# A change to a kernel

A Trainium2 kernel in raw Bass. Each change is traced through the code before it is run; then its result is given, and at the end why.

## The inputs

From the reference program:

~~~python
kernel_name = 'mk_conv_attn_hybrid_d2_conv_nhwc256_r2_33e697'
~~~

The reference program's inputs, by name, type and shape:

~~~text
x: float32 [4, 32, 32, 128]
L0_conv_W_up: float32 [512, 128]
L0_conv_conv_w: float32 [256, 1, 4]
L0_conv_conv_b: float32 [256]
L0_conv_Wq: float32 [64, 4, 4]
L0_conv_Wk: float32 [64, 4, 4]
L0_conv_Wv: float32 [64, 4, 4]
L0_conv_W_i: float32 [8, 768]
L0_conv_b_i: float32 [8]
L0_conv_W_f: float32 [8, 768]
L0_conv_b_f: float32 [8]
L0_conv_norm_w: float32 [256]
L0_conv_skip: float32 [256]
L0_conv_W_down: float32 [128, 256]
L1_attn_fc_w: float32 [128, 128]
L1_attn_fc_b: float32 [128]
L1_attn_score_w: float32 [128]
L1_ffn_Wr: float32 [128, 8]
L1_ffn_br: float32 [8]
L1_ffn_ln_g: float32 [8, 128]
L1_ffn_ln_b: float32 [8, 128]
L1_ffn_W1: float32 [8, 128, 512]
L1_ffn_b1: float32 [8, 512]
L1_ffn_W2: float32 [8, 512, 128]
L1_ffn_b2: float32 [8, 128]
~~~

## The kernel

This version passes the check below. Parts that the changes do not touch are left out, as marked.

~~~python
from contextlib import ExitStack
import concourse.bass as bass
from concourse import mybir
ALU = mybir.AluOpType
ACT = mybir.ActivationFunctionType
AX = mybir.AxisListType
F32 = mybir.dt.float32
BF16 = mybir.dt.bfloat16
I32 = mybir.dt.int32
U32 = mybir.dt.uint32
P = 128
B = 4
C = 128
S = 1024
T = S // P
N = B * P
TOK = B * S
INNER = 256
HALVES = INNER // P
NH = 8
DH = INNER // NH
HPH = NH // HALVES
DE = DH + 1
BH = B * NH
# ... lines 25 to 43 left out
def bc(ap, axis, n):
    shape = list(ap.shape)
    shape.insert(axis, n)
    return ap.unsqueeze(axis).broadcast_to(shape)
class Ring:
# ... lines 49 to 51 left out
    ORDER = ([(n, "next") for n in NEXT_X]
             + [(n, "late") for n in ("y0", "y1", "down0", "down1", "hnT", "fc", "score")]
             + [("z0", "now"), ("z1", "now")] + [(n, "next") for n in NEXT_K]
             + [("tT", "late"), ("logit", "late")] + [(n, "next") for n in NEXT_U] + [("count", "late")])
# ... lines 56 to 61 stand in the diff
        self.base["end"] = self.base["last"] + len(self.names["last"])
        assert prologue % 2 == 0 and len(self.names["first"]) % 2 == 0 and self.per % 2 == 0
    def pick(self, *stages):
        return [n for n, stage in self.ORDER if stage in stages]
    def use(self, t, name):
        kind = {0: "first", T - 1: "last", T: "end"}.get(t, "middle") if isinstance(t, int) else "middle"
        n = self.base[kind] + self.names[kind].index(name)
        return n % 2, (n // 2 + (t - 1) * (self.per // 2) if kind == "middle" else n // 2)
def block_kernel(nc, a, out):
    ctx = ExitStack()
    with ctx:
# ... lines 73 to 77 left out
        def sem(name):
            if name not in sems:
                sems[name] = ctx.enter_context(nc.semaphore(name))
            return sems[name]
        xs = nc.dram_tensor("expert_rows", [E * REGION + ROWS, XW], F32).ap()
        y2 = nc.dram_tensor("expert_out", [2 * TOK, C], F32).ap()
# ... lines 84 to 90 left out
        before = sb("before", [P, P], BF16)
        ones_b = sb("ones_b", [P, P], BF16)
        headmask = sb("headmask", [P, HPH, DE])
        pick = sb("pick", [96, NH, B], BF16)
        neghead = sb("neghead", [96, NH], BF16)
# ... lines 96 to 103 left out
        hsum = sb("hsum", [96, NH], BF16)
# ... lines 105 to 111 left out
        wgT = sb("wgT", [P, 6, 2 * NH])
        kg = sb("kg", [P, HALVES, P + 2 * NH])
        mg = sb("mg", [P, HALVES, 2 * NH])
# ... lines 115 to 129 left out
        x_tok = sb("x_tok", [P, B, T, C])
        xT = sb("xT", [C, B, S])
# ... lines 132 to 142 left out
        qT = sb("qT", [P, HALVES, B, P])
        qpT = sb("qpT", [P, HALVES, B, P])
        kT = sb("kT", [P, HALVES, B, P])
        ktok = sb("ktok", [P, B, INNER])
        vext = sb("vext", [P, B, NH, DE])
        vs = sb("vs", [P, B, NH, DE])
        gates = sb("gates", [P, 2, B, NH])
# ... lines 150 to 163 left out
        gtok = sb("gtok", [P, 2, B, NH])
# ... lines 165 to 167 left out
        KV = sb("KV", [P, HALVES * B, HPH * DE])
        KVm = sb("KVm", [P, HALVES * B, HPH * DE])
# ... lines 170 to 176 left out
        hn = sb("hn", [P, B, NH, DH])
# ... lines 178 to 229 left out
        def over(buf, lo, *shape):
            flat = buf[:] if len(buf.shape) == 2 else buf[:].rearrange(
                {3: "p a b -> p (a b)", 4: "p a b c -> p (a b c)", 5: "p a b c d -> p (a b c d)"}[len(buf.shape)])
            n = 1
            for d in shape[1:]:
                n *= d
            v = flat[0:shape[0], lo:lo + n]
            if len(shape) == 3:
                return v.rearrange("p (a b) -> p a b", a=shape[1])
            if len(shape) == 4:
                return v.rearrange("p (a b c) -> p a b c", a=shape[1], b=shape[2])
            return v
        wup_n = over(hn, 0, P, 4, C)
        wdn_n = over(hn, 4 * C, C, INNER)
        fcw_n = over(hn, 4 * C + INNER, C, C)
        bdT = over(dd, 0, P, 3, HALVES, P)
        wg_n = over(dsq, 0, 2 * NH, 3 * INNER)
        lngb_n = over(dsq, 3 * INNER, 2 * E, C)
        b1n = over(xrow, 0, E, F)
        bparts = over(xrow.bitcast(BF16), 2 * F, E, 3, C)
        past = over(qT, 0, 1, MOE_TILES, E)
        ina = over(kT, 0, 1, MOE_TILES, E)
        rowt = over(cacc, 0, 1, MOE_TILES, E)
        xin = [over(vs, 0, P, 4, SUBS, XW), over(vext, 0, P, 4, SUBS, XW)]
        hidT = [over(sz, 0, P, FK, ROWS), over(sx, 0, P, FK, ROWS)]
        yout = over(yT, 0, P, OUTS, SUBS, C)
# ... lines 256 to 263 stand in the diff
        pO = [pb(f"pO{i}", [P, 512]) for i in range(2)]
        PRO = ([f"x{i}" for i in range(8)] + ["wup", "wdn", "fcw", "bd0", "bd1", "gate", "lnT"]
               + ["gmean", "gvar", "geffx", "geffm"] + ["b1"]
               + Ring.NEXT_X + Ring.NEXT_K + Ring.NEXT_U)
        ring = Ring(len(PRO))
        def use(t, name):
            if t is None:
                n = PRO.index(name)
                return n % 2, n // 2
            return ring.use(t, name)
        def claim(eng, t, name):
            bank, n = use(t, name)
            if not (isinstance(n, int) and n == 0):
                eng.wait_ge(sem(f"general{bank}_read"), n)
            return pG[bank], sem(f"general{bank}_written")
        def arrived(eng, t, name):
            bank, n = use(t, name)
            eng.wait_ge(sem(f"general{bank}_written"), n + 1)
            return pG[bank], sem(f"general{bank}_read")
# ... lines 283 to 285 left out
        def wait_apart(eng, semaphore, value):
            eng.wait_ge(semaphore, value)
            if not isinstance(value, int):
# ... lines 289 to 298 left out
        def _(sp):
            for b in range(B):
                for h in range(2):
                    sp.dma_start(x_tok[:, b, 4 * h:4 * h + 4, :],
                                 x_d[b, 512 * h:512 * h + 512, :].rearrange("(t p) c -> p t c", p=P)
                                 ).then_inc(sem(f"x_loaded{b}{h}"), 16)
            with nc.allow_non_contiguous_dma(reason="small weights, once"):
# ... lines 306 to 318 left out
                ] + [(bif[NH * b:NH * b + NH, k:k + 1], g(("L0_conv_b_i", "L0_conv_b_f")[k], "(h a) -> h a", a=1))
                     for b in range(B) for k in range(2)]:
                    sp.dma_start(dst, src).then_inc(sem("vectors_loaded"), 16)
            sp.dma_start(w1[:, :, :], a["L1_ffn_W1"].rearrange("e d f -> d e f")).then_inc(sem("w1_loaded"), 16)
            for e in range(E):
                sp.dma_start(w2[:, e, :, :], a["L1_ffn_W2"][e].rearrange("(k p) d -> p k d", p=P)
                             ).then_inc(sem("w2_loaded"), 16)
            sp.wait_ge(sem("bparts_made"), 1)
            for k in range(3):
                sp.dma_start(b2p[k:k + 1, :, :], bparts[:, k:k + 1, :]).then_inc(sem("b2p_made"), 16)
            sp.wait_ge(sem("tails_known"), 1)
            sp.wait_ge(sem("pool_tables_made"), 1)
            for e in range(E):
                row = sp.value_load(tailrow[0:1, e:e + 1], min_val=0, max_val=E * REGION - ROWS)
                sp.dma_start(xs[bass.ds(row, ROWS), :].rearrange("(j p) c -> p j c", p=P), bc(tail[:, :], 1, SUBS)
                             ).then_inc(sem("tails_written"), 16)
            sp.dma_start(xs[E * REGION:E * REGION + ROWS, :].rearrange("(j p) c -> p j c", p=P),
                         bc(tail[:, :], 1, SUBS)).then_inc(sem("tails_written"), 16)
            sp.wait_ge(sem("tails_written"), 16 * (E + 1))
            for k in range(2):
                for b in range(B):
                    sp.wait_ge(sem(f"scattered{k}{b}"), 16 * T)
            sp.wait_ge(sem("table_made"), 1)
            def load(i, u):
                row = sp.value_load(firstrow[0:1, bass.ds(i, 1)], min_val=0, max_val=E * REGION)
                sp.dma_start(xin[u // 4][:, u % 4], xs[bass.ds(row, ROWS), :].rearrange("(j p) c -> p j c", p=P)
# ... lines 345 to 347 left out
            with sp.Fori(1, ROUNDS) as r:
                for u in range(UNROLL):
                    sp.wait_ge(sem(f"y_sent{u}"), 16 * SUBS * r)
                    load(r * UNROLL + u, u)
# ... lines 352 to 361 stand in the diff
                for dst, src in [
                    (wup_n[:, :, :], g("L0_conv_W_up", "(o p) c -> p o c", p=P)),
                    (wdn_n[:, :], g("L0_conv_W_down")),
                    (fcw_n[:, :], g("L1_attn_fc_w")),
# ... lines 366 to 368 left out
                    (wg_n[0:NH, :], g("L0_conv_W_i")),
                    (wg_n[NH:2 * NH, :], g("L0_conv_W_f")),
                ]:
                    act.dma_start(dst, src).then_inc(sem("matrices_loaded"), 16)
            for i in range(8):
                bank, read = arrived(act, None, f"x{i}")
                nc.scalar.activation(xT[:, i // 2, 512 * (i % 2):512 * (i % 2) + 512], bank[:, :],
                                     ACT.Copy).then_inc(read, 1)
            bank, read = arrived(act, None, "wup")
            nc.scalar.activation(wupT[:, :, :].rearrange("p o c -> p (o c)"), bank[:, :], ACT.Copy).then_inc(read, 1)
            bank, read = arrived(act, None, "wdn")
            nc.scalar.activation(wdnT[:, :, :].rearrange("p o c -> p (o c)"), bank[:, 0:256],
                                 ACT.Copy).then_inc(read, 1)
            bank, read = arrived(act, None, "fcw")
# ... lines 383 to 392 left out
            def xm_copy(t, src):
                for f in range(HALVES):
                    bank, read = arrived(act, src, f"xm{f}")
# ... lines 396 to 398 left out
            def qkv(t, src):
                for b in range(B):
                    bank, read = arrived(act, src, f"k{b}")
                    if b == 0 and not (isinstance(t, int) and t == 0):
                        act.wait_ge(sem("state_summed"), t)
                    nc.scalar.activation(ktok[:, b, :].rearrange("p (f c) -> p f c", f=2),
# ... lines 405 to 409 left out
                    bank, read = arrived(act, src, f"v{b}")
                    nc.scalar.activation(vext[:, b, :, 0:DH], bank[:, 0:INNER].rearrange("p (h d) -> p h d", h=NH),
                                         ACT.Copy).then_inc(read, 1)
            def qkv2(t, src):
                bank, read = arrived(act, src, "gateT")
# ... lines 415 to 424 left out
                for n, (name, dst) in enumerate([("q0", qT[:, 0]), ("q1", qT[:, 1]), ("kT0", kT[:, 0]), ("kT1", kT[:, 1])]):
                    bank, read = arrived(act, src, name)
                    nc.scalar.activation(dst.rearrange("p b i -> p (b i)"), bank[:, :], ACT.Copy,
                                         scale=DH ** -0.5 if n < 2 else 1.0).then_inc(read, 1)
            def qkv3(t, src):
# ... lines 430 to 437 left out
                bank, read = arrived(act, src, "gtok")
                if not (isinstance(t, int) and t == 0):
                    act.wait_ge(sem("norm_taken"), 2 * t)
                nc.scalar.activation(gtok[:, 0].rearrange("p b h -> p (b h)"), bank[:, 0:BH],
                                     ACT.Copy).then_inc(sem("gscale_ready"), 1)
                nc.scalar.activation(gtok[:, 1].rearrange("p b h -> p (b h)"), bank[:, BH:2 * BH],
                                     ACT.Copy).then_inc(read, 1)
            def exps(t, h):
                act.wait_ge(sem("exponents_ready"), NH * t + h + 1)
                if not (isinstance(t, int) and t == 0 and h < 2):
                    act.wait_ge(sem("weighted"), NH * t + h - 1)
                nc.scalar.activation(D[:, h % 2].rearrange("p b i -> p (b i)"), pA[h % 2][:, :], ACT.Exp
                                     ).then_inc(sem("decay_ready"), 1)
            def out_copy(t, f):
                act.wait_ge(sem("half_ready"), 2 * t + f + 1)
                if not (isinstance(t, int) and t == 0):
# ... lines 454 to 457 left out
            def attn1(t, s):
                bank, read = arrived(act, t, "hnT")
                nc.scalar.activation(hnmT[:, :, :].rearrange("p b i -> p (b i)"), bank[:, :], ACT.Copy
                                     ).then_inc(read, 1)
            def attn1b(t, s):
                bank, read = arrived(act, t, "fc")
# ... lines 464 to 468 left out
            def attn3(t, s):
                bank, read = arrived(act, t, "tT")
                nc.scalar.activation(xtT[:, :, :].rearrange("p b i -> p (b i)"), bank[:, :], ACT.Copy
                                     ).then_inc(read, 1)
            def attn4(t, s):
                act.wait_ge(sem("pex_ready"), s + 1)
                nc.scalar.activation(pex[:, :, :], pex[:, :, :], ACT.Exp).then_inc(sem("pex_exp"), 1)
# ... lines 476 to 481 left out
            def silu_z(t):
                for f in range(HALVES):
                    bank, read = arrived(act, t, f"z{f}")
                    nc.scalar.activation(sz[:, f].rearrange("p b i -> p (b i)"), bank[:, :], ACT.Silu
                                         ).then_inc(read, 1)
            def step(t):
                first, last = (isinstance(t, int) and t == 0), (isinstance(t, int) and t == T - 1)
# ... lines 489 to 497 left out
                if not first:
                    attn1(t, t - 1)
                exps(t, 6)
                if not first:
# ... lines 502 to 507 left out
                if not first:
# ... lines 509 to 513 left out
                if not first:
# ... lines 515 to 542 left out
            for t in range(T):
                act.wait_ge(sem("sum_done"), t + 1)
                act.dma_start(out_d[:, t * P:(t + 1) * P, :].rearrange("b p c -> p b c"),
                              x_tok[:, :, t, :]).then_inc(sem("stored"), 16)
            act.wait_ge(sem("stored"), 16 * T)
        @block.tensor
        def _(pe):
# ... lines 550 to 562 left out
            bank, written = claim(pe, None, "wdn")
# ... lines 564 to 566 left out
            bank, written = claim(pe, None, "fcw")
            tr(bank[:, 0:C], fcw_n[:, :], ident[:, :]).then_inc(written, 1)
            pe.wait_ge(sem("bdT_made"), 6)
            for f in range(HALVES):
                bank, written = claim(pe, None, f"bd{f}")
# ... lines 572 to 574 left out
            bank, written = claim(pe, None, "gate")
# ... lines 576 to 578 left out
            bank, written = claim(pe, None, "lnT")
            pe.wait_ge(sem("vectors_loaded"), 16 * 20)
            tr(bank[:, 0:2 * E], lngb_n[:, :], ident[0:16, 0:16]).then_inc(written, 1)
            bank, written = claim(pe, None, "gmean")
            pe.wait_ge(sem("gstats_done"), B)
            mm(bank[:, 0:B], avg4[:, :], gmv[:, :, 0], start=True, stop=True).then_inc(written, 1)
            bank, written = claim(pe, None, "gvar")
            pe.wait_ge(sem("gvar_in"), 1)
            mm(bank[:, 0:B], avg4[:, :], gv[:, :], start=True, stop=True).then_inc(written, 1)
            bank, written = claim(pe, None, "geffx")
            taken(pe, None, "gate")
# ... lines 590 to 593 left out
            bank, written = claim(pe, None, "geffm")
# ... lines 595 to 597 left out
            bank, written = claim(pe, None, "b1")
# ... lines 599 to 601 left out
            def up(t, src, lo, names):
                for f in range(HALVES):
                    bank, written = claim(pe, src, names[f])
                    if isinstance(t, int):
                        rhs = xT[:, :, P * t:P * t + P]
                    else:
                        rhs = xT[:, :, bass.ds(t * P, P)]
                    mm(bank[:, :], wupT[:, lo + f, :], rhs, start=True, stop=True).then_inc(written, 1)
            def qkv(t, src):
# ... lines 611 to 613 left out
                for b in range(B):
                    bank, written = claim(pe, src, f"k{b}")
# ... lines 616 to 622 left out
                    bank, written = claim(pe, src, f"v{b}")
# ... lines 624 to 626 left out
            def qkv2(t, src):
                bank, written = claim(pe, src, "gateT")
# ... lines 629 to 631 left out
                for w, names in ((0, ("q0", "q1")), (1, ("kT0", "kT1"))):
                    for f in range(HALVES):
                        bank, written = claim(pe, src, names[f])
                        mm(bank[:, :], bd[:, w, f, :], xact[:, f].rearrange("p b i -> p (b i)"),
                           start=True, stop=True).then_inc(written, 1)
            def qkv3(t, src):
                for f in range(HALVES):
                    bank, written = claim(pe, src, f"uq{f}")
# ... lines 640 to 643 left out
                bank, written = claim(pe, src, "gtok")
# ... lines 645 to 648 left out
            def head(t, h):
                f, q = h // HPH, DH * (h % HPH)
                if not (isinstance(t, int) and t == 0 and h < 2):
                    pe.wait_ge(sem("decay_ready"), NH * t + h - 1)
                A = pA[h % 2]
                mm(A[:, :], parts[:, 0, :], bc(pick[:, h, :], 2, P), start=True, stop=False)
# ... lines 655 to 657 left out
                if not (isinstance(t, int) and t == 0 and h < 2):
                    pe.wait_ge(sem("weighted"), NH * t + h - 1)
                for b in range(B):
                    last = mm(pS[h % 2][:, P * b:P * b + P], kT[q:q + DH, f, b, :], qT[q:q + DH, f, b, :],
                              start=True, stop=True)
                last.then_inc(sem("scores_ready"), 1)
            def from_state(t, f):
                if not (isinstance(t, int) and t == 0 and f == 0):
                    pe.wait_ge(sem("half_copied"), 4 * t + 2 * f)
                for b in range(B):
                    mm(pO[b // 2][:, (b % 2) * HPH * DE:(b % 2 + 1) * HPH * DE], qpT[:, f, b, :],
                       KVm[:, f * B + b, :], start=(b % 2 == 0), stop=False, skip_group_check=True)
            def values(t, h):
                pe.wait_ge(sem("weighted"), NH * t + h + 1)
# ... lines 672 to 677 left out
            def state(t):
                pe.wait_ge(sem("vs_ready"), t + 1)
                for b in range(B):
                    bank = (pA + pS)[b]
                    for f in range(HALVES):
                        last = mm(bank[:, f * HPH * DE:(f + 1) * HPH * DE], ktok[:, b, P * f:P * f + P],
                                  vs[:, b, HPH * f:HPH * f + HPH, :].rearrange("p h d -> p (h d)"),
                                  start=True, stop=True)
                last.then_inc(sem("state_summed"), 1)
            def attn1(t, s):
                bank, written = claim(pe, t, "hnT")
                pe.wait_ge(sem("h1_ready"), B * s + B)
                for b in range(B):
                    last = tr(bank[:, P * b:P * b + P], hnm[:, b, :], ident[:, :])
                last.then_inc(written, 1)
            def attn1b(t, s):
                bank, written = claim(pe, t, "fc")
# ... lines 695 to 697 left out
            def attn2(t, s):
                bank, written = claim(pe, t, "score")
                taken(pe, t, "fc")
# ... lines 701 to 703 left out
            def attn3(t, s):
                bank, written = claim(pe, t, "tT")
# ... lines 706 to 708 left out
                last.then_inc(written, 1)
            def attn3b(t, s):
                bank, written = claim(pe, t, "logit")
                taken(pe, t, "tT")
# ... lines 713 to 720 stand in the diff
                for b in range(B):
                    for b2 in range(b + 1, B):
                        mm(bank[:, E * b2:E * b2 + E], ones_b[:, :], selb[:, b, :], start=False, stop=False,
                           skip_group_check=True)
                    last = mm(bank[:, B * E:B * E + E], ones_b[:, :], selb[:, b, :], start=False, stop=(b == B - 1),
                              skip_group_check=True)
                last.then_inc(written, 1)
            def turn_heads(t, s):
                for f in range(HALVES):
                    bank, written = claim(pe, t, f"y{f}")
                    pe.wait_ge(sem("hn_ready"), 2 * s + f + 1)
                    for b in range(B):
                        last = tr(bank[:, P * b:P * b + P],
                                  hn[:, b, HPH * f:HPH * f + HPH, :].rearrange("p h d -> p (h d)"), ident[:, :])
                    last.then_inc(written, 1)
            def down(t, s):
                for k in range(2):
                    bank, written = claim(pe, t, f"down{k}")
# ... lines 739 to 751 left out
            def begin(t):
                pe.wait_ge(sem("parts_ready"), t + 1)
                if not (isinstance(t, int) and t == 0):
                    pe.wait_ge(sem("state_taken"), HALVES * B * t)
                head(t, 0)
            def step(t):
                first, last = (isinstance(t, int) and t == 0), (isinstance(t, int) and t == T - 1)
                if first:
# ... lines 760 to 764 left out
                pe.wait_ge(sem("state_ready"), t + 1)
# ... lines 766 to 769 left out
                if not first:
# ... lines 771 to 773 left out
                if not first:
# ... lines 775 to 780 left out
                if not first:
                    attn1(t, t - 1)
                head(t, 6)
                values(t, 5)
                if not first:
                    attn1b(t, t - 1)
                head(t, 7)
                values(t, 6)
                if not first:
# ... lines 790 to 798 stand in the diff
                    attn3(t, t - 1)
                    attn3b(t, t - 1)
                if not last:
# ... lines 802 to 814 stand in the diff
            attn4(T, T - 1)
            def turn_in(r, u):
                pe.wait_ge(sem(f"rows_loaded{u}"), 16 * (r + 1))
                if not (isinstance(r, int) and r == 0 and u < 2):
# ... lines 819 to 822 left out
            def hidden(r, u):
                i = UNROLL * r + u
                pe.wait_ge(sem("inputs_ready"), i + 1)
                if not (isinstance(r, int) and r == 0 and u < 2):
# ... lines 827 to 833 left out
            def result(r, u):
                i = UNROLL * r + u
                pe.wait_ge(sem("gelu_done"), i + 1)
                if not (isinstance(r, int) and r == 0 and u < 2):
# ... lines 838 to 845 left out
            def round_(r, more):
                for u in range(UNROLL):
# ... lines 848 to 854 left out
                    elif not (isinstance(r, int) and r == 0):
# ... lines 856 to 864 left out
        def _(dve):
# ... lines 866 to 874 left out
            chain(v.memset(KV[:, :, :], 0.0))
            chain(v.memset(mhalf[:, :], -0.5))
            chain(v.memset(eones[:, :], 1.0))
            v.memset(KVm[:, :, :], 0.0).then_inc(sem("state_ready"), 1)
            for i in range(8):
                bank, n = use(None, f"x{i}")
                dve.wait_ge(sem(f"general{bank}_read"), n + 1)
                v.bn_stats(gst[:, i // 2, i % 2, :], xT[:, i // 2, 512 * (i % 2):512 * (i % 2) + 512]
# ... lines 883 to 888 left out
            for w in range(3):
                for f in range(HALVES):
                    v.tensor_tensor(bdT[:, w, f, :].rearrange("p (n d) -> p n d", d=4),
                                    block4[:, :].rearrange("p (n d) -> p n d", d=4),
                                    bc(wqkv_n[:, w, f, :], 1, 32), ALU.mult).then_inc(sem("bdT_made"), 1)
            for f in range(HALVES):
                bank, read = arrived(dve, None, f"bd{f}")
                v.tensor_copy(bd[:, :, f, :], bank[:, 0:3 * P].rearrange("p (w c) -> p w c", w=3)).then_inc(read, 1)
            bank, read = arrived(dve, None, "gate")
            v.tensor_copy(wgT[:, :, :].rearrange("p j g -> p (j g)"), bank[:, 0:96]).then_inc(read, 1)
            bank, read = arrived(dve, None, "lnT")
            v.tensor_copy(lngbT[:, :], bank[:, 0:2 * E]).then_inc(read, 1)
            bank, read = arrived(dve, None, "gmean")
# ... lines 902 to 906 left out
            bank, read = arrived(dve, None, "gvar")
            v.tensor_scalar(gr[:, :], bank[:, 0:B], GN_EPS, None, ALU.add).then_inc(read, 1)
            dve.wait_ge(sem("gr_done"), 1)
            for b in range(B):
                v.tensor_scalar(xT[:, b, :], xT[:, b, :], gm[:, b:b + 1], gr[:, b:b + 1], ALU.subtract, ALU.mult
                                ).then_inc(sem("xn_ready"), 1)
            bank, read = arrived(dve, None, "geffx")
            chain(v.tensor_copy(kg[:, 0, P:P + 16], bank[:, 0:16]))
            v.tensor_copy(kg[:, 1, 0:16], bank[:, 16:32]).then_inc(read, 1)
            bank, read = arrived(dve, None, "geffm")
# ... lines 917 to 922 left out
            bank, read = arrived(dve, None, "b1")
# ... lines 924 to 930 left out
            def halo(t, f):
                if isinstance(t, int) and t == 0:
# ... lines 933 to 945 left out
            def gate(t, src):
                taken(dve, src, "gateT")
                if isinstance(t, int) and t == 0:
                    v.memset(rcar[:, 0:1], NEG).then_inc(sem("gate_chain"), 1)
                else:
                    v.tensor_copy(rcar[:, 0:1], gc[:, 1, P - 1:P]).then_inc(sem("gate_chain"), 1)
                v.tensor_scalar(fmin[:, :], gpre[:, 1, :], 0.0, None, ALU.min
                                ).then_inc(sem("gate_chain"), 1)
                dve.wait_ge(sem("fln_done"), t + 1)
                dve.wait_ge(sem("gate_chain"), 10 * t + 2)
                v.tensor_tensor_scan(lc[:, :], fmin[:, :], fabs[:, :], lcar[:, 0:1], ALU.add, ALU.subtract
                                     ).then_inc(sem("gate_chain"), 1)
                dve.wait_ge(sem("gate_chain"), 10 * t + 3)
                v.tensor_copy(lcar[:, :], lc[:, P - 1:P]).then_inc(sem("gate_chain"), 1)
                v.tensor_tensor(gc[:, 0, :], gpre[:, 0, :], lc[:, :], ALU.subtract).then_inc(sem("g_done"), 1)
                dve.wait_ge(sem("g_done"), t + 1)
                dve.wait_ge(sem("gate_chain"), 10 * t + 4)
                v.tensor_tensor_scan(gc[:, 1, :], gc[:, 0, :], gc[:, 0, :], rcar[:, 0:1], ALU.max, ALU.max
                                     ).then_inc(sem("c_ready"), 1)
                dve.wait_ge(sem("c_ready"), t + 1)
                v.tensor_scalar(rcar[:, 1:2], gc[:, 1, P - 1:P], -1.0, None, ALU.mult).then_inc(sem("r_end_ready"), 1)
                v.tensor_tensor(fmin[:, :], lc[:, :], gc[:, 1, :], ALU.add).then_inc(sem("m_ready"), 1)
                v.tensor_copy(parts[0:BH], gc[:, :, :]).then_inc(sem("gate_chain"), 1)
                dve.wait_ge(sem("gate_chain"), 10 * t + 5)
                v.tensor_tensor(r1[:, :, :], gc[:, :, :], parts[0:BH], ALU.subtract).then_inc(sem("gate_chain"), 1)
                dve.wait_ge(sem("gate_chain"), 10 * t + 6)
                v.tensor_copy(parts[BH:2 * BH], r1[:, :, :]).then_inc(sem("gate_chain"), 1)
                v.tensor_copy(gmid[:, :, :], r1[:, :, :]).then_inc(sem("gate_chain"), 1)
                dve.wait_ge(sem("gate_chain"), 10 * t + 8)
                v.tensor_tensor(r2[:, :, :], r1[:, :, :], gmid[:, :, :], ALU.subtract).then_inc(sem("gate_chain"), 1)
                dve.wait_ge(sem("gate_chain"), 10 * t + 9)
                v.tensor_copy(parts[2 * BH:3 * BH], r2[:, :, :]).then_inc(sem("gate_chain"), 1)
                dve.wait_ge(sem("gate_chain"), 10 * t + 10)
                v.tensor_tensor(cexp[:, :, :], bc(parts[:, 1, :], 1, B), bc(ofbatch[:, :], 2, P), ALU.mult
                                ).then_inc(sem("parts_ready"), 1)
            def qprime(t, src):
                for f in range(HALVES):
                    bank, read = arrived(dve, src, f"uq{f}")
                    taken(dve, src, f"q{f}")
                    v.tensor_tensor(qpT[:, f].rearrange("p b i -> p (b i)"), qT[:, f].rearrange("p b i -> p (b i)"),
                                    bank[:, :], ALU.mult).then_inc(sem("qp_ready"), 1)
                    v.tensor_copy(decay[:, f, :], bank[:, :].rearrange("p (b i) -> p b i", b=B)[:, :, P - 1]
                                  ).then_inc(read, 1)
            def weigh(t, h):
                dve.wait_ge(sem("decay_ready"), NH * t + h + 1)
                dve.wait_ge(sem("scores_ready"), NH * t + h + 1)
                v.tensor_tensor(PT[:, h % 2].rearrange("p b i -> p (b i)"), pS[h % 2][:, :],
                                D[:, h % 2].rearrange("p b i -> p (b i)"), ALU.mult).then_inc(sem("weighted"), 1)
            def new_state(t):
                dve.wait_ge(sem("state_summed"), t + 1)
                for b in range(B):
                    for f in range(HALVES):
                        v.scalar_tensor_tensor(KV[:, f * B + b, :], KV[:, f * B + b, :], decay[:, f, b:b + 1],
                                               (pA + pS)[b][:, f * HPH * DE:(f + 1) * HPH * DE],
                                               ALU.mult, ALU.add).then_inc(sem("state_taken"), 1)
            def norm_a(t, f):
# ... lines 1002 to 1015 left out
                v.tensor_tensor(dd[:, f].rearrange("p b h d -> p (b h) d"), num.rearrange("p b h d -> p (b h) d"),
                                bc(mu[:, f].rearrange("p b h -> p (b h)"), 2, DH), ALU.subtract
                                ).then_inc(sem("norm_read"), 1)
            def norm_b(t, f):
                dve.wait_ge(sem("dsq_done"), 2 * t + f + 1)
                v.tensor_reduce(var[:, f], dsq[:, f], AX.X, ALU.add).then_inc(sem("norm_chain"), 1)
                dve.wait_ge(sem("norm_chain"), 8 * (2 * t + f) + 6)
                v.tensor_tensor(var[:, f], var[:, f], rr[:, f], ALU.mult).then_inc(sem("norm_chain"), 1)
                dve.wait_ge(sem("norm_chain"), 8 * (2 * t + f) + 7)
                v.tensor_tensor(var[:, f], var[:, f], rr[:, f], ALU.mult).then_inc(sem("norm_chain"), 1)
                dve.wait_ge(sem("norm_chain"), 8 * (2 * t + f) + 8)
                v.tensor_scalar(var[:, f], var[:, f], 1.0 / DH, LN_EPS, ALU.mult, ALU.add).then_inc(sem("var_c"), 1)
            def norm2(t, f):
# ... lines 1029 to 1031 left out
                v.tensor_tensor(hn[:, :, HPH * f:HPH * f + HPH, :], dd[:, f], bc(rr[:, f], 3, DH), ALU.mult
                                ).then_inc(sem("hn_ready"), 1)
            def gated(t, s, f):
                bank, read = arrived(dve, t, f"y{f}")
# ... lines 1036 to 1041 left out
            def row(t, b):
                if isinstance(t, int):
                    return x_tok[:, b, t, :]
                return x_tok[:, b, bass.ds(t, 1), :].rearrange("p a c -> p (a c)")
            def xtok(t, k):
                if isinstance(t, int):
                    return x_tok[:, 2 * k:2 * k + 2, t, :]
                return x_tok[:, 2 * k:2 * k + 2, bass.ds(t, 1), :].rearrange("p b a c -> p b (a c)")
            def residual(t, s):
                for k in range(2):
                    bank, read = arrived(dve, t, f"down{k}")
                    v.tensor_tensor(x1[:, 2 * k:2 * k + 2, :], xtok(s, k), bank[:, 0:2 * C].rearrange(
                        "p (b c) -> p b c", b=2), ALU.add).then_inc(read, 1)
                taken(dve, t, "down0")
                taken(dve, t, "down1")
                for b in range(B):
                    v.bn_stats(st1[:, b, :], x1[:, b, :]).then_inc(sem("residual_chain"), 1)
                for b in range(B):
                    wait_apart(dve, sem("residual_chain"), 2 * B * s + b + 1)
                    v.bn_aggr(mv1[:, b, :], st1[:, b, :]).then_inc(sem("residual_chain"), 1)
                dve.wait_ge(sem("residual_chain"), 2 * B * s + 2 * B)
                v.tensor_scalar(rs1[:, :], mv1[:, :, 1], LN_EPS, None, ALU.add).then_inc(sem("var1_ready"), 1)
            def attn1(t, s):
                dve.wait_ge(sem("rs1_ready"), s + 1)
                for b in range(B):
                    v.tensor_scalar(hnm[:, b, :], x1[:, b, :], mv1[:, b, 0:1], rs1[:, b:b + 1], ALU.subtract,
                                    ALU.mult).then_inc(sem("h1_ready"), 1)
            def attn2(t, s):
                bank, read = arrived(dve, t, "score")
# ... lines 1071 to 1075 left out
                v.tensor_tensor(wat[:, :, :], bc(esc[:, :], 1, B), bc(emax[:, :], 2, B), ALU.subtract
# ... lines 1077 to 1079 left out
            def attn3(t, s):
# ... lines 1081 to 1087 left out
                v.tensor_tensor(wat[:, :, :], wat[:, :, :], bc(wsum[:, :], 2, B), ALU.mult).then_inc(sem("softmax_chain"), 1)
# ... lines 1089 to 1104 left out
            def attn4(t, s):
                dve.wait_ge(sem("rs3_ready"), s + 1)
                for b in range(B):
                    v.tensor_scalar(xt[:, b, :], row(s, b), mv3[:, b, 0:1], rs3[:, b:b + 1], ALU.subtract,
                                    ALU.mult).then_inc(sem("xt_ready"), 1)
                v.tensor_tensor(v2[:, :], rs3[:, :], rs3[:, :], ALU.mult).then_inc(sem("variance_chain"), 1)
                dve.wait_ge(sem("variance_chain"), 2 * s + 1)
                v.tensor_tensor(v2[:, :], v2[:, :], mv3[:, :, 1], ALU.mult).then_inc(sem("variance_chain"), 1)
                dve.wait_ge(sem("variance_chain"), 2 * s + 2)
                v.tensor_scalar(v2[:, :], v2[:, :], LN_EPS, None, ALU.add).then_inc(sem("v2_ready"), 1)
            def attn5(t, s):
                bank, read = arrived(dve, t, "logit")
                v.tensor_tensor(lg[:, :, :], bank[:, 0:B * E].rearrange("p (b e) -> p b e", b=B), bc(brb[:, :], 1, B),
                                ALU.add).then_inc(read, 1)
                taken(dve, t, "logit")
                v.tensor_reduce(lmax[:, :], lg[:, :, :], AX.X, ALU.max).then_inc(sem("rank_chain"), 1)
                other = bc(lg[:, :, :], 2, E)
                own = bc(lg[:, :, :], 3, E)
                v.tensor_tensor(cmp[:, :, :, :], other, own, ALU.is_gt).then_inc(sem("rank_chain"), 1)
                v.tensor_tensor(ceq[:, :, :, :], other, own, ALU.is_equal).then_inc(sem("rank_chain"), 1)
                dve.wait_ge(sem("rank_chain"), 6 * s + 1)
                v.tensor_tensor(pex[:, :, :], lg[:, :, :], bc(lmax[:, :], 2, E), ALU.subtract
                                ).then_inc(sem("pex_ready"), 1)
                dve.wait_ge(sem("rank_chain"), 6 * s + 3)
                v.tensor_tensor(ceq[:, :, :, :].rearrange("p b e f -> p b (e f)"),
                                ceq[:, :, :, :].rearrange("p b e f -> p b (e f)"),
                                bc(lower8[:, :, :].rearrange("p e f -> p (e f)"), 1, B), ALU.mult
                                ).then_inc(sem("rank_chain"), 1)
                dve.wait_ge(sem("rank_chain"), 6 * s + 4)
                v.tensor_tensor(cmp[:, :, :, :], cmp[:, :, :, :], ceq[:, :, :, :], ALU.add).then_inc(sem("rank_chain"), 1)
                dve.wait_ge(sem("rank_chain"), 6 * s + 5)
                v.tensor_reduce(rank[:, :, :], cmp[:, :, :, :], AX.X, ALU.add).then_inc(sem("rank_chain"), 1)
                dve.wait_ge(sem("rank_chain"), 6 * s + 6)
# ... lines 1138 to 1145 stand in the diff
                v.tensor_tensor(offs[:, :], offs[:, :], bank[:, B * E:B * E + E], ALU.add).then_inc(read, 1)
                dve.wait_ge(sem("pex_exp"), s + 1)
                dve.wait_ge(sem("oh_done"), 2 * s + 2)
                v.tensor_tensor(tmpk[:, :, :, :].rearrange("p k b e -> p k (b e)"),
                                oh[:, :, :, :].rearrange("p k b e -> p k (b e)"),
                                bc(pex[:, :, :].rearrange("p b e -> p (b e)"), 1, 2), ALU.mult
# ... lines 1152 to 1158 left out
                if not (isinstance(s, int) and s == 0):
# ... lines 1160 to 1163 left out
                v.tensor_tensor(xrow[:, :, :, C].rearrange("p b k -> p k b"), wk[:, :, :], bc(wks[:, :], 1, 2),
# ... lines 1165 to 1169 left out
                for b in range(B):
                    v.tensor_scalar(xrow[:, b, :, 0:C], bc(xt[:, b, :], 1, 2), rs4[:, b:b + 1], None, ALU.mult
                                    ).then_inc(sem("row_part"), 1)
                v.tensor_tensor(tmpk[:, :, :, :].rearrange("p k b e -> p k (b e)"),
                                oh[:, :, :, :].rearrange("p k b e -> p k (b e)"),
                                bc(pos[:, :, :].rearrange("p b e -> p (b e)"), 1, 2), ALU.mult
# ... lines 1176 to 1186 left out
            gate(0, None)
            qprime(0, None)
            dve.wait_ge(sem("b2p_made"), 48)
            chain(v.tensor_copy(offs[:, :], region0[:, :]))
            def step(t):
                first, last = (isinstance(t, int) and t == 0), (isinstance(t, int) and t == T - 1)
                weigh(t, 0)
                if not first:
                    norm2(t - 1, 0)
                    norm2(t - 1, 1)
                weigh(t, 1)
                weigh(t, 2)
                if not first:
# ... lines 1200 to 1234 stand in the diff
            between(dve, step)
            for f in range(HALVES):
                norm2(T - 1, f)
            for f in range(HALVES):
# ... lines 1239 to 1244 stand in the diff
            attn5(T, T - 1)
            attn6(T, T - 1)
            taken(dve, T, "count")
            chain(v.tensor_copy(tailrow[:, :], offs[0:1, :]))
# ... lines 1249 to 1255 left out
            tile_i = bc(til[:, :], 2, E)
            chain(v.tensor_tensor(past[:, :, :], bc(tend[:, :], 1, MOE_TILES), tile_i, ALU.is_le))
# ... lines 1258 to 1260 left out
            chain(v.tensor_tensor(ina[:, :, :], bc(tbeg[:, :], 1, MOE_TILES), tile_i, ALU.is_le))
            chain(v.tensor_tensor(ina[:, :, :], ina[:, :, :], past[:, :, :], ALU.subtract))
            chain(v.tensor_tensor(rowt[:, :, :], tile_i, bc(tbeg[:, :], 1, MOE_TILES), ALU.subtract))
            chain(v.tensor_scalar(rowt[:, :, :], rowt[:, :, :], float(ROWS), None, ALU.mult))
            chain(v.tensor_tensor(rowt[:, :, :], rowt[:, :, :], bc(region0[0:1, :], 1, MOE_TILES), ALU.add))
# ... lines 1266 to 1282 left out
            def y_out(r, u):
                i = UNROLL * r + u
                dve.wait_ge(sem("result_ready"), i + 1)
                if not (isinstance(r, int) and r == 0 and u < OUTS):
# ... lines 1287 to 1291 left out
            def round_(r, more):
                packed = dve.value_load(ahead[0:1, bass.ds(r, 1)], min_val=0, max_val=E ** UNROLL - 1)
                for u in range(UNROLL):
# ... lines 1295 to 1301 left out
                    elif not (isinstance(r, int) and r == 0):
# ... lines 1303 to 1305 left out
            chain(v.tensor_tensor(digits[:, :, :], shifted, bc(power[:, :], 1, ROUNDS), ALU.mult))
# ... lines 1307 to 1313 left out
            round_(0, True)
            with dve.Fori(1, ROUNDS - 1) as r:
                round_(r, True)
# ... lines 1317 to 1327 stand in the diff
            g = nc.gpsimd
            made = [0]
            def chain(ins):
                made[0] += 1
# ... lines 1332 to 1348 left out
            chain(g.memset(headmask[:, :, :], 1.0))
            hm = headmask[:, :, :]
# ... lines 1351 to 1353 left out
            for k in range(3):
                chain(select(pick[BH * k:BH * k + BH, :, :], [[1, NH], [NH, B]], ALU.not_equal, 1.0, 0, -1))
            chain(g.memset(spread[:, :, :, :, :], 0.0))
            for f in range(HALVES):
                chain(select(spread[:, f], [[NH, B], [1, HPH], [0, DH]], ALU.not_equal, 1.0, HPH * f, -1))
# ... lines 1359 to 1363 left out
            for h in range(2, NH):
# ... lines 1365 to 1383 left out
            def values_scaled(t):
                w = gtok[:, 0].rearrange("p b h -> p (b h)")
                g.tensor_tensor(vs[:, :, :, :].rearrange("p b h d -> p (b h) d"),
                                vext[:, :, :, :].rearrange("p b h d -> p (b h) d"), bc(w, 2, DE), ALU.mult
                                ).then_inc(sem("vs_ready"), 1)
# ... lines 1389 to 1392 left out
            def rsqrt(ap, n, ready, count, done):
                pool.wait_ge(sem(ready), count)
                g.tensor_tensor(ap, ap, mhalf[:, 0:n], ALU.pow).then_inc(sem(done), 1)
            def scatter(s):
                wait_apart(pool, sem("slots_ready"), s + 1)
                wait_apart(pool, sem("row_part"), (2 + B) * (s + 1))
                for k in range(2):
                    for b in range(B):
                        g.indirect_dma_start(
                            xs, bass.IndirectOffsetOnAxis(slot[:, k, b:b + 1].bitcast(U32), 0), xrow[:, b, k, :], None
                        ).then_inc(sem(f"scattered{k}{b}"), 16)
            def late(s):
                rsqrt(rs3[:, :], B, "var3_ready", s + 1, "rs3_ready")
            def late2(s):
                pool.wait_ge(sem("v2_ready"), s + 1)
                g.tensor_tensor(rs4[:, :], v2[:, :], mhalf[:, 0:B], ALU.pow).then_inc(sem("rs4_ready"), 1)
            def head_rstd(t, f):
                rsqrt(var[:, f].rearrange("p b h -> p (b h)"), B * HPH, "var_c", 2 * t + f + 1, "rstd_ready")
# ... lines 1411 to 1419 stand in the diff
                for f in range(HALVES):
                    g.tensor_scalar(sx[:, f], xact[:, f], vecs[:, 2, f:f + 1], 0.0, ALU.mult, ALU.add
                                    ).then_inc(sem("sx_ready" if f else "sx_half"), 1)
                if not first:
# ... lines 1424 to 1442 stand in the diff
            def send(r, u):
                wait_apart(pool, sem("y_weighted"), UNROLL * r + u + 1)
                for j in range(SUBS):
                    g.indirect_dma_start(
                        y2, bass.IndirectOffsetOnAxis(xin[u // 4][:, u % 4, j, C + 1:C + 2].bitcast(U32), 0),
# ... lines 1448 to 1473 left out
~~~

## The check

Each version is built for the chip and then run in the instruction-level simulator with its race detector on. The run must end, and the outputs must be finite and agree with the reference within bounds. A version can fail by a data race, a semaphore race, a deadlock, NaN or inf, wrong values, a read of memory that it has not written, or a refusal by the build. The simulator fills memory that was never written with NaN and refuses most reads of bytes that still belong to an earlier tile.

## Change 1, to the kernel above

~~~diff
--- before.py
+++ after.py
@@ -56,6 +56,8 @@
     def __init__(self, prologue):
         self.names = {"first": self.pick("now", "next"), "middle": self.pick("now", "next", "late"),
                       "last": self.pick("now", "late"), "end": self.pick("late")}
+        self.names["last"].remove("count")
+        self.names["end"].insert(self.names["end"].index("fc") + 1, "count_before")
         self.per = len(self.names["middle"])
         self.base = {"first": prologue, "middle": prologue + len(self.names["first"])}
         self.base["last"] = self.base["middle"] + (T - 2) * self.per
@@ -256,8 +258,9 @@
         xeT = over(osb, 0, C, WBUFS, ROWS)
         w1f = [over(buf, F * i, C, F) for buf in (D, xact) for i in range(2)]
         w2f = [over(buf, F * i, P, FK * C) for buf in (PT, qpT) for i in range(2)]
-        ya = over(xT, 0, P, 4, 2 * B * C)
-        ya = ya.rearrange("p i (g c) -> p i g c", c=C)
+        ya = [over(xT, 2 * B * C * i, P, 2 * B * C) for i in range(4)]
+        ya += [over(buf, 0, P, 2 * B * C) for buf in (kT, qT, hn, ktok)]
+        ya = [buf.rearrange("p (g c) -> p g c", c=C) for buf in ya]
         pG = [pb(f"pG{i}", [P, 512]) for i in range(2)]
         pA = [pb(f"pA{i}", [P, 512]) for i in range(2)]
         pS = [pb(f"pS{i}", [P, 512]) for i in range(2)]
@@ -352,10 +355,8 @@
             for u in range(UNROLL):
                 sp.wait_ge(sem(f"y_sent{u}"), 16 * SUBS * ROUNDS)
             for t in range(T):
-                if t >= 4:
-                    sp.wait_ge(sem("sum_done"), t - 3)
-                sp.dma_start(ya[:, t % 4], y2.rearrange("(kb t p) c -> t p kb c", kb=2 * B, p=P)[t]
-                             ).then_inc(sem(f"y_loaded{t % 4}"), 16)
+                sp.dma_start(ya[t], y2.rearrange("(kb t p) c -> t p kb c", kb=2 * B, p=P)[t]
+                             ).then_inc(sem(f"y_loaded{t}"), 16)
         @block.scalar
         def _(act):
             with nc.allow_non_contiguous_dma(reason="small weights, once"):
@@ -713,8 +714,8 @@
                 for b in range(B):
                     last = mm(bank[:, E * b:E * b + E], xtT[:, b, :], wr[:, :], start=True, stop=True)
                 last.then_inc(written, 1)
-            def attn4(t, s):
-                bank, written = claim(pe, t, "count")
+            def attn4(t, s, name="count"):
+                bank, written = claim(pe, t, name)
                 pe.wait_ge(sem("sel_ready"), s + 1)
                 mm(bank[:, 0:B * E], before[:, :], selb[:, :, :].rearrange("p b e -> p (b e)"), start=True,
                    stop=False, skip_group_check=True)
@@ -790,9 +791,9 @@
                     attn2(t, t - 1)
                 up(t, t, 2, ("z0", "z1"))
                 values(t, 7)
-                pe.wait_ge(sem("decay_ready"), NH * t + NH)
-                state(t)
                 if not last:
+                    pe.wait_ge(sem("decay_ready"), NH * t + NH)
+                    state(t)
                     qkv(t + 1, t)
                     qkv2(t + 1, t)
                 if not first:
@@ -802,13 +803,14 @@
                     qkv3(t + 1, t)
                 if not last:
                     begin(t + 1)
-                if not first:
+                if not first and not last:
                     attn4(t, t - 1)
             between(pe, step)
             turn_heads(T, T - 1)
             down(T, T - 1)
             attn1(T, T - 1)
             attn1b(T, T - 1)
+            attn4(T, T - 2, "count_before")
             attn2(T, T - 1)
             attn3(T, T - 1)
             attn3b(T, T - 1)
@@ -1138,8 +1140,8 @@
                 for k in range(2):
                     v.tensor_scalar(oh[:, k], rank[:, :, :], float(k), None, ALU.is_equal).then_inc(sem("oh_done"), 1)
                 v.tensor_scalar(selb[:, :, :], rank[:, :, :], 1.5, None, ALU.is_lt).then_inc(sem("sel_ready"), 1)
-            def attn6(t, s):
-                bank, read = arrived(dve, t, "count")
+            def attn6(t, s, name="count"):
+                bank, read = arrived(dve, t, name)
                 v.tensor_tensor(pos[:, :, :], bank[:, 0:B * E].rearrange("p (b e) -> p b e", b=B),
                                 bc(offs[:, :], 1, B), ALU.add).then_inc(sem("route_chain"), 1)
                 dve.wait_ge(sem("route_chain"), 7 * s + 1)
@@ -1200,35 +1202,39 @@
                     gated(t, t - 1, 0)
                     gated(t, t - 1, 1)
                 weigh(t, 3)
-                if not first:
-                    residual(t, t - 1)
-                weigh(t, 4)
                 if not last:
                     conv(t + 1, t, [0])
                     halo(t + 2, 0)
+                if not first:
+                    residual(t, t - 1)
+                weigh(t, 4)
                 weigh(t, 5)
+                if not first:
+                    attn1(t, t - 1)
                 if not last:
                     conv(t + 1, t, [1])
                     halo(t + 2, 1)
-                if not first:
-                    attn1(t, t - 1)
                 weigh(t, 6)
                 norm_a(t, 0)
                 weigh(t, 7)
                 if not first:
                     attn2(t, t - 1)
                 norm_b(t, 0)
-                new_state(t)
+                if not last:
+                    new_state(t)
                 norm_a(t, 1)
                 if not first:
                     attn3(t, t - 1)
+                if last:
+                    norm_b(t, 1)
                     attn4(t, t - 1)
-                if not last:
-                    gate(t + 1, t)
+                    return
+                if not first:
+                    attn4(t, t - 1)
+                gate(t + 1, t)
                 if not first:
                     attn5(t, t - 1)
-                if not last:
-                    qprime(t + 1, t)
+                qprime(t + 1, t)
                 norm_b(t, 1)
                 if not first:
                     attn6(t, t - 1)
@@ -1239,6 +1245,8 @@
                 gated(T, T - 1, f)
             residual(T, T - 1)
             attn1(T, T - 1)
+            attn5(T, T - 2)
+            attn6(T, T - 2, "count_before")
             attn2(T, T - 1)
             attn3(T, T - 1)
             attn4(T, T - 1)
@@ -1317,11 +1325,11 @@
             round_(ROUNDS - 1, False)
             y_out(ROUNDS - 1, UNROLL - 1)
             for t in range(T):
-                dve.wait_ge(sem(f"y_loaded{t % 4}"), 16 * (t // 4 + 1))
-                v.tensor_tensor(x_tok[:, :, t, :], x_tok[:, :, t, :], ya[:, t % 4, 0:B], ALU.add
+                dve.wait_ge(sem(f"y_loaded{t}"), 16)
+                v.tensor_tensor(x_tok[:, :, t, :], x_tok[:, :, t, :], ya[t][:, 0:B], ALU.add
                                 ).then_inc(sem("sum_a"), 1)
                 dve.wait_ge(sem("sum_a"), t + 1)
-                v.tensor_tensor(x_tok[:, :, t, :], x_tok[:, :, t, :], ya[:, t % 4, B:2 * B], ALU.add
+                v.tensor_tensor(x_tok[:, :, t, :], x_tok[:, :, t, :], ya[t][:, B:2 * B], ALU.add
                                 ).then_inc(sem("sum_done"), 1)
         @block.gpsimd
         def _(pool):
@@ -1411,9 +1419,10 @@
             def row_rstd(s):
                 rsqrt(rs1[:, :], B, "var1_ready", s + 1, "rs1_ready")
             def step(t):
-                first = isinstance(t, int) and t == 0
-                pool.wait_ge(sem("gscale_ready"), t + 1)
-                values_scaled(t)
+                first, last = (isinstance(t, int) and t == 0), (isinstance(t, int) and t == T - 1)
+                if not last:
+                    pool.wait_ge(sem("gscale_ready"), t + 1)
+                    values_scaled(t)
                 wait_apart(pool, sem("xact_ready"), 2 * t + 2)
                 if not first:
                     wait_apart(pool, sem("y_ready"), 2 * t)
@@ -1424,19 +1433,26 @@
                     row_rstd(t - 1)
                 square(t, 0)
                 head_rstd(t, 0)
-                pool.wait_ge(sem("state_taken"), B * HALVES * (t + 1))
-                g.tensor_tensor(KVm[:, :, :], KV[:, :, :],
-                                bc(headmask[:, :, :].rearrange("p h d -> p (h d)"), 1, HALVES * B),
-                                ALU.mult).then_inc(sem("state_ready"), 1)
+                if not last:
+                    pool.wait_ge(sem("state_taken"), B * HALVES * (t + 1))
+                    g.tensor_tensor(KVm[:, :, :], KV[:, :, :],
+                                    bc(headmask[:, :, :].rearrange("p h d -> p (h d)"), 1, HALVES * B),
+                                    ALU.mult).then_inc(sem("state_ready"), 1)
                 square(t, 1)
                 if not first:
                     late(t - 1)
+                if last:
+                    head_rstd(t, 1)
+                    late2(t - 1)
+                    return
+                if not first:
                     late2(t - 1)
                 head_rstd(t, 1)
                 if not first:
                     scatter(t - 1)
             between(pool, step)
             row_rstd(T - 1)
+            scatter(T - 2)
             late(T - 1)
             late2(T - 1)
             scatter(T - 1)
~~~

### Trace

1. Hunks in order.
 - Ring: "count" leaves the "last" names. "count_before" enters the "end" names after "fc". The base of "end" moves down by one.
 - `ya`: four slots in xT become eight buffers, four in xT plus kT, qT, hn and ktok.
 - SP: the `sum_done` throttle goes. There are eight loads, on `y_loaded0` to `y_loaded7`.
 - PE: `attn4` takes a name. In the last step `state`, its `decay_ready` wait and `attn4` are skipped. After the loop `attn4(T, T - 2, "count_before")` is added between fc and score.
 - DVE: `attn6` takes a name. conv and attn1 move earlier. The last step skips `new_state` and returns after `attn4`. After the loop `attn5(T, T - 2)` and `attn6(T, T - 2, "count_before")` are added. The final sum uses `ya[t]`.
 - Pool: the last step skips `values_scaled` and the KVm update and returns after `late2`. `scatter(T - 2)` moves to the tail.
 - ACT's step is not in the diff.

2. Sizes of `ya`: 2*B*C is 1024 elements per partition. xT has B*S = 4096, which gives four slices. kT and qT have 2*4*128 = 1024, hn has 4*8*32 = 1024, and ktok has 4*256 = 1024. All of them fit exactly, with no growth in SBUF.

3. Do earlier users of kT, qT, hn and ktok collide with the loads? SP issues the loads only after `sp.wait_ge(sem(f"y_sent{u}"), 16 * SUBS * ROUNDS)` for every u. `past` in qT and `ina` in kT are DVE table work, and SP waits on `table_made` before any row load. The heads and `turn_heads` come before the expert rounds on PE. The adds wait `y_loaded{t}` at 16, with one DMA per semaphore. The Trainium skill's DMA page says that only the full 16 means all data has landed, and here one semaphore serves one load. No fault is found here.

4. Ring, with T = 8. Call L the base of "last". The assert makes prologue, first and `per` even, so L is even.
 - "last" takes the late and now names of ORDER without count: y0, y1, down0, down1, hnT, fc, score, z0, z1, tT, logit. That is 11 names, indices 0 to 10.
 - "end" starts at L+11: y0, y1, down0, down1, hnT, fc, count_before, score, tT, logit, count.
 - PE's claims in the last step keep this order: attn2 (score), up (z0, z1), attn3 (tT), attn3b (logit). The tail claims turn_heads, down, attn1, attn1b, count_before, attn2, attn3, attn3b, attn4. Both match the list.

5. Banks and counts around the boundary. `use` returns `n % 2, n // 2` for "last" and "end".
 - last logit: n = L+10, bank 0, use number L/2+5.
 - end y0: n = L+11, bank 1, use number L/2+5.
 - end y1: n = L+12, bank 0, use number L/2+6.

 `claim` does `eng.wait_ge(sem(f"general{bank}_read"), n)`. The claim of end y1 therefore needs `general0_read` at L/2+6. That count includes the read of every earlier use of bank 0, the last logit among them.

6. Who reads the last step's logit? PE writes it through `attn3b(t, t - 1)` with t = 7. The printed reader is DVE's attn5: `bank, read = arrived(dve, t, "logit")`, whose `tensor_tensor` does `.then_inc(read, 1)`. In the last step DVE now runs `norm_b(t, 1)`, `attn4(t, t - 1)` and `return`, so attn5 is not reached with t = 7. The work for token tile 6 is called later as `attn5(T, T - 2)`. With t = T, `arrived` looks up the "end" logit, n = L+20, and not the "last" one. No call of attn5 uses (7, "logit"), so that read increment never comes from it.

7. Could another read make up the count? Each named use has one increment of its `read` semaphore, by design of `claim` and `arrived`. Uses 0 to L/2+4 of bank 0 give L/2+5 reads. PE waits for L/2+6. Later increments on bank 0 belong to uses that PE writes only after this claim. The wait is not met.

8. The engines at the stop.
 - PE, in `turn_heads(T, T - 1)`: f = 0 claims y0 on bank 1. Its predecessor there is tT (L+9, use number L/2+4), which ACT's `attn3` reads. f = 1 claims y1 on bank 0 and waits on the missing read.
 - DVE, after norm2: `gated(T, T - 1, 0)` consumes y0. `gated(T, T - 1, 1)` then runs `arrived(dve, t, "y1")`, which needs PE's write of y1. DVE sits there, ahead of its `attn5(T, T - 2)` in program order.

 PE waits on a bank read and DVE waits on PE. Neither can move.

9. Would the cycle vanish with the right ring position for attn5? The order alone still blocks: DVE calls gated for both halves before attn5, while y1 in bank 0 needs logit read first. There is also a second cycle with the arguments as printed. attn5 would wait for the end logit, which PE writes after `attn4(T, T - 2, "count_before")`. That call waits `sel_ready` at s+1 = 7, an increment made inside the same attn5. So the stop rests on more than one wait.

10. ACT: its `attn4(t, s)` waits `pex_ready` at s+1, which attn5 increments. The place of its call in the last step is left out, so nothing further is built on it.

11. Does anything fail earlier in the last step?
 - Pool skips the `state_taken` wait together with DVE's `new_state`, and PE's `state` goes with its reader. These removals are consistent.
 - Pool order is square(7,1), late(6), head_rstd(7,1), late2(6). DVE order is norm_a(7,1), attn3, norm_b(7,1), attn4. `late` needs `var3_ready` from DVE's earlier work, head_rstd needs `var_c` from norm_b, and late2 needs `v2_ready` from attn4. This chain is acyclic.
 - `gate_chain`, `route_chain` and `rank_chain` thresholds go by s, and s = 6 still precedes s = 7 in DVE order.

12. Middle trips: conv moves ahead of residual, and attn1 ahead of conv[1]. conv's waits are left out, so no finding is placed on them. In the first step attn1 and residual are absent. A race from this reorder would be only a possibility. The pA and pS banks lose `state(T-1)`; their next users are the expert rounds, which PE does not reach.

13. Weighing. The certain fault on every schedule is the unread last logit in bank 0. It blocks PE's claim of end y1, with DVE blocked on y1 in turn. It is met at the start of the tail, before any expert work. The forecast is a deadlock. The remaining doubt lies in the left-out lines of conv and of ACT's step.

Verdict before the run: it deadlocks (chance of passing: 3 in 100).

### Result

The version deadlocked.

~~~text
DeadlockException: Deadlock detected!
simulate(): machine quiescent with 12 timeline(s) still parked — deadlock:
  Core 0: DVE waits for PE, PE waits for DVE.
  The program has branches, so an instruction said to be still to come may never run.
  Core 0: DVE is stuck at I-3541 (EventSemaphore, just before kernel.py:1040): general0_written (Sem150) is 125 and must be >= 126. PE I-2090 (Matmult, kernel.py:734) would add 1, but comes 4 instructions after I-2086, where PE is stuck; 4 more instructions would add to it.
  Core 0: PE is stuck at I-2086 (EventSemaphore, just before kernel.py:734): general0_read (Sem151) is 124 and must be >= 125. DVE I-3542 (TensorScalarPtr, kernel.py:1040) would add 1, but comes 1 instruction after I-3541, where DVE is stuck; 5 more instructions would add to it.
  Core 0: SP is stuck at I-94 (EventSemap
~~~

## Trying a fix

Steps 6 and 8 found it: general0_read at 124 of 125 is PE's y1 claim lacking the (7, "logit") read; DVE's 125 of 126 is gated awaiting y1. Step 9 adds the order: attn5 for tile 6 needs t = T - 1 and must precede gated.

~~~diff
--- before.py
+++ after.py
@@ -1229,4 +1229,5 @@
                     norm_b(t, 1)
                     attn4(t, t - 1)
+                    attn5(t, t - 1)
                     return
                 if not first:
@@ -1246,5 +1247,4 @@
             residual(T, T - 1)
             attn1(T, T - 1)
-            attn5(T, T - 2)
             attn6(T, T - 2, "count_before")
             attn2(T, T - 1)
~~~

DVE now reads the last logit before gated, so general0_read reaches 125 and PE can write y1. The same call raises sel_ready to 7 before count_before, and pex_ready to 7 for ACT. The count, attn6 and scatter of tile 6 stay in the tail, and rank_chain keeps its order. What remains is a hidden wait in the left-out expert rounds, for instance on the skipped state_taken, or a race there; neither looks likely. Chance of passing: 85 in 100.

The patched version passed the check.

The run confirms that the read frees both engines and that no hidden wait in the expert rounds fails the check; the patched version was not run on a chip. It cures the fault. "must precede gated" is too wide: only `gated(T, T - 1, 1)` needs it first. The patch gives up deferring tile 6's `attn5`, so `norm2` queues behind it; `attn5(T - 1, T - 2)` just before the `gated` loop would, by the printed waits, also serve.

## Why change 1 failed

The rule is in `claim` and `arrived`: a bank's next use waits for the reads of all its earlier uses, and `arrived` waits for the write of the use that its name and step pick, so a reader that names a later use cannot supply the missing read. Before the change `attn5(t, t - 1)` ran in the last step, ahead of the tail. These are plain semaphore waits on independent engines, so a chip would hang as well (not run).

The trace in hindsight. The forecast was right, by the real cause. Step 6 decided it: the return drops the only reader of the last logit. Steps 5 and 7 gave the count and step 8 the DVE side. One remark in step 11 is false: the `gate_chain` thresholds go by the `t` of `gate(t, src)`, as in `10 * t + 2`, and not by s; only `route_chain` and `rank_chain` go by s. The forecast did not rest on it. Step 9's second cycle, the end logit behind `attn4(T, T - 2, "count_before")` and its `sel_ready` wait, is real in the printed code; the patched version lacks it, since `attn5(t, t - 1)` in the last step takes the earlier logit. Steps 10 and 12 touched on left-out lines: ACT's step, conv's waits and the next users of pA and pS. The patched version's pass speaks for them in the simulator only.

To carry over. When a consumer is moved out of a loop's last step into the code after the loop, check that it still names the ring slot its producer used, and that it runs before the consumer's engine waits on a later use of the same bank or on work that needs one.
